# A change to a kernel

A Trainium2 kernel in raw Bass. Each change is traced through the code before it is run; then its result is given, and at the end why.

## The inputs

From the reference program:

~~~python
kernel_name = 'mk_seq_postln_d2_jaxref_r8_f668f7'
~~~

The reference program's inputs, by name, type and shape:

~~~text
L0_attn_inp: float32 [16, 256, 128]
L0_attn_W_in: float32 [128, 512]
L0_attn_conv_w: float32 [4, 1, 256]
L0_attn_conv_b: float32 [256]
L0_attn_W_x: float32 [256, 32]
L0_attn_W_dt: float32 [256, 256]
L0_attn_b_dt: float32 [256]
L0_attn_W_out: float32 [256, 128]
L0_attn_A: float32 [256, 16]
L0_attn_D: float32 [256]
L0_ffn_w_gate: float32 [352, 128]
L0_ffn_w_up: float32 [352, 128]
L0_ffn_w_down: float32 [128, 352]
L1_attn_Wq: float32 [128, 128]
L1_attn_Wk: float32 [128, 128]
L1_attn_Wv: float32 [128, 128]
L1_attn_Wo: float32 [128, 128]
L1_attn_lambda_q1: float32 [8]
L1_attn_lambda_k1: float32 [8]
L1_attn_lambda_q2: float32 [8]
L1_attn_lambda_k2: float32 [8]
L1_attn_ln_w: float32 [16]
L1_attn_ln_b: float32 [16]
L1_ffn_k0: bool [256, 512]
L1_ffn_k1: bool [512, 512]
L1_ffn_k2: bool [512, 128]
L1_ffn_s0: float32 []
L1_ffn_s1: float32 []
L1_ffn_s2: float32 []
~~~

## The kernel

This version passes the check below. Parts that the changes do not touch are left out, as marked.

~~~python
import math
from contextlib import ExitStack
import concourse.bass as bass
from concourse import mybir
ALU = mybir.AluOpType
ACT = mybir.ActivationFunctionType
AX = mybir.AxisListType
F32 = mybir.dt.float32
BF16 = mybir.dt.bfloat16
I32 = mybir.dt.int32
U8 = mybir.dt.uint8
P = 128
BATCH, SEQ, DM = 16, 256, 128
TILES = BATCH * SEQ // P
GT = 4
GTOK = GT * P
GROUPS = TILES // GT
DI, NS, TAPS = 256, 16, 4
CH = DI // P
LN_EPS = 1e-5
def layout(sizes):
    at, out = 0, {}
    for name, n in sizes:
        out[name] = (at, at + n)
# ... lines 25 to 32 stand in the diff
FFN_N = 2 * 3 * DM + HID
ATT_COLS, ATT_N = layout([
    ("wqkv", 5 * DM), ("wo", DM), ("cos", 2 * DM), ("sin", 2 * DM), ("lam", 32), ("lnwc", 1), ("lnbc", 1),
])
# ... lines 37 to 39 left out
KB_N = (2 + 4) * 512 + 4 * DM
X_BLOCKS = GT * DM // QB
EARLY_N = MAMBA_N + FFN_N + (2 + QB) * (FFN_N // QB) + (2 + 4 * QB) * X_BLOCKS
LATE_N = 13056
LAMBDA_INIT = 0.8 - 0.6 * math.exp(-0.3 * 12)
def wait(eng, sem, value):
    if not (isinstance(value, int) and value <= 0):
        eng.wait_ge(sem, value)
# ... lines 48 to 70 left out
def layer_norm_stats(dve, nc, r, stats, mv, veps, chain, base):
    tiles = r.shape[1]
    for j in range(tiles):
        last = nc.vector.bn_stats(stats[:, j, :], r[:, j, :])
    last.then_inc(chain, 1)
    dve.wait_ge(chain, base + 1)
    nc.vector.tensor_copy(veps[:, 0:1], stats[:, 0, 0:1])
    for j in range(tiles):
        last = nc.vector.bn_aggr(mv[:, j, :], stats[:, j, :])
    last.then_inc(chain, 1)
    dve.wait_ge(chain, base + 2)
def normalize_tiles(nc, out, r, mv, rstd, done):
    for j in range(r.shape[1]):
        last = nc.vector.tensor_scalar(out[:, j, :], r[:, j, :], mv[:, j, 0:1], rstd[:, j:j + 1],
                                       ALU.subtract, ALU.mult)
    last.then_inc(done, 1)
class Quant:
    def __init__(self, sb, sem, name, nb, inplace=None):
        self.nb = nb
        self.scale = sb(name + "_scale", [P, nb])
# ... lines 91 to 98 left out
def quant_scale(nc, dve, k, q, src, m):
# ... lines 100 to 103 left out
    nc.vector.tensor_reduce(q.scale[:], src, AX.X, ALU.max, apply_absolute_value=True).then_inc(q.front, 1)
    dve.wait_ge(q.front, b + 1)
    nc.vector.tensor_scalar(q.scale[:], q.scale[:], 1.0 / 6.0, 1e-12, ALU.mult, ALU.max).then_inc(q.front, 1)
    dve.wait_ge(q.front, b + 2)
    nc.vector.reciprocal(q.inv[:], q.scale[:]).then_inc(q.front, 1)
# ... lines 109 to 120 left out
def quant_middle(nc, pool, q, m):
    pool.wait_ge(q.front, 6 * m + 6)
    nc.gpsimd.tensor_tensor(q.q, q.xs, q.magic[:], ALU.add).then_inc(q.middle, 1)
# ... lines 124 to 129 left out
def ffn_blocks(k, m):
    return k.x_all[:, bass.ds(GT * m, GT), :].rearrange("p a (b e) -> p (a b) e", e=QB)
def mamba_phase(nc, k):
    UNITS = CH * NS
    RA, RD, RH, RS = 4, 8, 8, 4
    LAG = 4
    NQ, QS = 4, NS // 4
    POOL_C = [c == 1 and s * 9 % 16 < 9 for s in range(NS) for c in range(CH)]
    SKIP_AT = 14
    ctx = ExitStack()
    with ctx:
        def sb(name, shape, dt=F32):
            return ctx.enter_context(nc.sbuf_tensor("m_" + name, shape, dt))
        def ps(name, shape, dt=F32):
            return ctx.enter_context(nc.psum_tensor("m_" + name, shape, dt))
        def sem(name):
            return ctx.enter_context(nc.semaphore("m_" + name))
        def col(name):
            a, b = MAMBA_COLS[name]
            return k.mprm[:, a:b]
        w_in, w_x, w_dt, w_out = col("w_in"), col("w_x"), col("w_dt"), col("w_out")
# ... lines 151 to 160 stand in the diff
        bcs = sb("bcs", [2 * NS, GTOK])
        sp_a = sb("sp_a", [P, CH, GTOK])
        sp_r = sb("sp_r", [P, CH, GTOK])
        delta = sb("delta", [P, 2, CH, GTOK])
        du = sb("du", [P, 2, CH, GTOK])
        Bt = sb("Bt", [P, NS, GTOK])
        Ct = sb("Ct", [P, NS, GTOK])
        dBu = sb("dBu", [P, RD, GTOK])
# ... lines 169 to 185 stand in the diff
        half_ready = sem("half_ready")
        rstd_step = sem("rstd_step")
        zeros_ready = sem("zeros_ready")
        center_ready = sem("center_ready")
        diag_ready = sem("diag_ready")
        wcent_done = sem("wcent_done")
        wk_ready = sem("wk_ready")
        wz_ready = sem("wz_ready")
# ... lines 194 to 196 left out
        u_ready = sem("u_ready")
        z_done = sem("z_done")
# ... lines 199 to 201 left out
        bc_took = sem("bc_took")
# ... lines 203 to 206 left out
        sp_step = sem("sp_step")
        delta_ready = sem("delta_ready")
# ... lines 209 to 211 left out
        scan_ready = sem("scan_ready")
        hcd_ready = sem("hcd_ready")
        hcp_ready = sem("hcp_ready")
# ... lines 215 to 223 stand in the diff
        def on_dve(n, i):
            return UNITS * n + i - on_pool(n, i)
        def dram_rows(m, row):
            return k.bcd[m % 2, row:row + QS, :].unsqueeze(0).broadcast_to([P, QS, GTOK])
        block = ctx.enter_context(nc.Block())
        @block.sync
        def _(sp):
            for m in range(GROUPS):
                sp.wait_ge(bc_took, m + 1)
                sp.dma_start(k.bcd[m % 2], bcs[:]).then_inc(bc_out, 16)
                sp.wait_ge(bc_out, 16 * (m + 1))
                for q in range(NQ):
                    last = 2 * QS * (q + 1)
                    wait(sp, drive_ready, UNITS * (m - 1) + last)
                    sp.dma_start(Bt[:, QS * q:QS * q + QS, :], dram_rows(m, QS * q)).then_inc(b_in[q], 16)
                    if m:
                        wait(sp, hcd_ready, on_dve(m - 1, last))
                        wait(sp, hcp_ready, on_pool(m - 1, last))
                    sp.dma_start(Ct[:, QS * q:QS * q + QS, :], dram_rows(m, NS + QS * q)).then_inc(c_in[q], 16)
        @block.vector
        def _(dve):
            def scan(n, i):
# ... lines 246 to 248 left out
                decay = dA[g % RA][:].rearrange("p a b -> p (a b)")
# ... lines 250 to 253 left out
                else:
                    out = decay
                nc.vector.tensor_tensor_scan(out, decay, dBu[:, g % RD], 0.0, ALU.mult, ALU.add).then_inc(scan_ready, 1)
# ... lines 257 to 265 left out
            def drive_factor(m, c):
                dve.wait_ge(delta_ready, CH * m + c + 1)
                nc.vector.tensor_tensor(du[:, m % 2, c], delta[:, m % 2, c], u[:, m % 2, c],
                                        ALU.mult).then_inc(du_ready, 1)
            def leave(m):
                dve.wait_ge(acc_done, UNITS * (m + 1))
# ... lines 272 to 299 stand in the diff
            quant_scale(nc, dve, k, k.qw, k.wts[:].rearrange("p (b e) -> p b e", e=QB), 0)
            quant_abs(nc, dve, k.qw, 0)
# ... lines 302 to 307 stand in the diff
                for i in range(UNITS):
                    if n < GROUPS:
                        scan(n, i)
                        if i and not POOL_C[i - 1]:
                            times_c(n, i - 1)
                    if i == 2 and n >= 1:
                        leave(n - 1)
                        if n == GROUPS:
# ... lines 316 to 325 stand in the diff
                    times_c(n, UNITS - 1)
            dve.wait_ge(norm_chain, GROUPS)
        @block.scalar
# ... lines 329 to 335 stand in the diff
                nc.scalar.activation(zraw[:, c], pp[c][:], ACT.Copy).then_inc(z_took, 1)
            def silus(m):
                for c in range(CH):
                    act.wait_ge(conv_done, CH * m + c + 1)
                    wait(act, y_step, CH * (m - 1))
                    nc.scalar.activation(u[:, m % 2, c], pp[c][:], ACT.Silu,
                                         bias=conv_b[:, c:c + 1]).then_inc(u_ready, 1)
            def gates(m):
                act.wait_ge(z_took, CH * m + CH)
                wait(act, y_step, CH * m)
                nc.scalar.activation(gate[:].rearrange("p a b -> p (a b)"), zraw[:].rearrange("p a b -> p (a b)"),
                                     ACT.Silu).then_inc(gate_ready, 1)
# ... lines 348 to 354 stand in the diff
                    act.wait_ge(dt_done, CH * m + c + 1)
                    wait(act, delta_ready, CH * (m - 1) + c + 1)
                    nc.scalar.activation(sp_r[:, c], src[:], ACT.Relu, bias=b_dt[:, c:c + 1]).then_inc(sp_step, 1)
                elif step == 1:
                    nc.scalar.activation(sp_a[:, c], src[:], ACT.Abs, bias=b_dt[:, c:c + 1]).then_inc(sp_step, 1)
                else:
                    act.wait_ge(sp_step, 7 * m + 3 * c + 2)
                    nc.scalar.activation(sp_a[:, c], sp_a[:, c], ACT.Exp, scale=-1.0).then_inc(sp_step, 1)
            def log(m):
                act.wait_ge(sp_step, 7 * m + 6)
                nc.scalar.activation(sp_a[:].rearrange("p a b -> p (a b)"), sp_a[:].rearrange("p a b -> p (a b)"),
                                     ACT.Ln, bias=1.0).then_inc(sp_step, 1)
            def decays(n, i):
                s, c = divmod(i, CH)
                g = UNITS * n + i
                if s == 0:
                    act.wait_ge(delta_ready, CH * n + c + 1)
                before = (n, i - RA) if i >= RA else (n - 1, UNITS + i - RA)
                if before[0] >= 0 and not POOL_C[before[1]]:
                    act.wait_ge(hcd_ready, on_dve(before[0], before[1] + 1))
                    nc.scalar.activation(dA[g % RA][:, :, 0:1], zero[:], ACT.Copy)
                else:
                    wait(act, scan_ready, g - RA + 1)
# ... lines 378 to 393 stand in the diff
                if i == 23:
# ... lines 395 to 409 stand in the diff
            for n in range(GROUPS):
                for i in range(UNITS):
                    decays(n, i)
                    if n + 1 < GROUPS:
# ... lines 414 to 422 stand in the diff
            def sum_delta(m, c):
                pool.wait_ge(sp_step, 7 * m + 7)
                nc.gpsimd.tensor_tensor(delta[:, m % 2, c], sp_a[:, c], sp_r[:, c], ALU.add).then_inc(delta_ready, 1)
# ... lines 426 to 435 left out
            def times_c(n, i):
                s = i // CH
                g = UNITS * n + i
                pool.wait_ge(scan_ready, g + 1)
                pool.wait_ge(c_in[s // QS], 16 * (n + 1))
# ... lines 441 to 462 stand in the diff
                    if n < GROUPS and i % CH == 0:
                        drive(n, i // CH)
                    a, b = (n, i - LAG) if i >= LAG else (n - 1, UNITS + i - LAG)
                    if 0 <= a < GROUPS and POOL_C[b]:
                        times_c(a, b)
                    if i in (26, 27) and n + 1 < GROUPS:
                        sum_delta(n + 1, i - 26)
# ... lines 470 to 476 stand in the diff
                return nc.tensor.matmul(out, lhsT, rhs, start=start, stop=stop)
            def turn_x(m):
                wait(pe, z_took, CH * (m - 1) + 1)
                for j in range(GT):
                    last = nc.tensor.transpose(pp[0][:, P * j:P * j + P], k.x_all[:, GT * m + j, :], ident)
# ... lines 482 to 506 stand in the diff
                              c == 0, c == CH - 1)
                last.then_inc(dt_done, 1)
            def accumulate(n, i):
                s, c = divmod(i, CH)
                g = UNITS * n + i
                if POOL_C[i]:
                    pe.wait_ge(hcp_ready, on_pool(n, i + 1))
                else:
# ... lines 515 to 556 stand in the diff
                step(0, i)
            pe.wait_ge(diag_ready, CH)
            for n in range(GROUPS + 1):
                for i in range(UNITS):
                    if n < GROUPS:
                        accumulate(n, i)
                    if n + 1 < GROUPS:
# ... lines 564 to 566 left out
def ffn_phase(nc, k):
    HB, XB = HID // QB, DM // QB
# ... lines 569 to 574 left out
    sb = k.late.take
    def sem(name):
        return k.ctx.enter_context(nc.semaphore("f_" + name))
# ... lines 578 to 590 left out
    var = sb("var", [P, GT])
    eps = sb("eps", [P, GT])
    veps = sb("veps", [P, GT])
    rstd = sb("rstd", [P, GT])
# ... lines 595 to 624 left out
    var_ready = sem("var_ready")
    const_ready = sem("const_ready")
    rstd_step = sem("rstd_step")
    rstd_ready = sem("rstd_ready")
    norm_chain = sem("norm_chain")
# ... lines 630 to 633 left out
    def sync(sp):
        sp.dma_start(k.identb[:], k.identb_dram).then_inc(k.identb_loaded, 16)
        sp.dma_start(k.aprm[:], k.aprm_dram).then_inc(k.aprm_loaded, 16)
        sp.dma_start(k.kb[:], k.kbits_dram).then_inc(k.kbits_loaded, 16)
        sp.dma_start(k.scl[:], k.scl_dram).then_inc(k.kbits_loaded, 16)
# ... lines 639 to 641 left out
        for dst, src in [(t[STACK:MAX_ROW], zeros.broadcast_to([n, ATT_RING, w])) for t in (k.qs, k.ks)] + [
                (k.ks[MAX_ROW:MAX_ROW + 3], ones.broadcast_to([3, ATT_RING, w]))]:
            sp.dma_start(dst.rearrange("p r m t -> p r (m t)"), src).then_inc(k.const_loaded, 16)
            k.const_loads += 1
        for slot in range(ATT_RING):
            sp.dma_start(k.vx[:, slot].rearrange("p t h c -> p t (h c)"),
                         k.vrow_dram.unsqueeze(1).broadcast_to([P, SEQ // P, HEADS * 32])).then_inc(k.const_loaded, 16)
# ... lines 649 to 652 left out
    def vector(dve):
# ... lines 654 to 679 left out
        def back_x(m):
# ... lines 681 to 683 left out
            scale = x_scale if m else qx.scale[:]
            nc.vector.tensor_tensor(qx.out, qx.q, scale.unsqueeze(2).broadcast_to([P, NXB, QB]),
                                    ALU.mult).then_inc(x_back, 1)
        def scale_h(m):
            b = 5 * m
            src = hid[:].rearrange("p a (b e) -> p (a b) e", e=QB)
            scale = h_scale[m % 2]
            dve.wait_ge(hid_ready, GT * m + GT)
            wait(dve, h_back, m - 1)
            nc.vector.tensor_reduce(scale, src, AX.X, ALU.max, apply_absolute_value=True).then_inc(h_step, 1)
            dve.wait_ge(h_step, b + 1)
            nc.vector.tensor_scalar(scale, scale, 1.0 / 6.0, 1e-12, ALU.mult, ALU.max).then_inc(h_step, 1)
            dve.wait_ge(h_step, b + 2)
            nc.vector.reciprocal(h_inv, scale).then_inc(h_step, 1)
# ... lines 698 to 712 left out
        nc.vector.memset(eps[:], LN_EPS).then_inc(const_ready, 1)
# ... lines 714 to 740 left out
    def gpsimd(pool):
        pool.wait_ge(const_ready, 1)
        def step(n):
            m = n - 3
            if has(m):
                pool.wait_ge(var_ready, m + 1)
                nc.gpsimd.tensor_tensor(veps[:], var[:], eps[:], ALU.add).then_inc(rstd_step, 1)
                pool.wait_ge(rstd_step, m + 1)
                wait(pool, norm_chain, m)
                nc.gpsimd.tensor_tensor(rstd[:], veps[:], k.neg_half[:, 0:GT], ALU.pow).then_inc(rstd_ready, 1)
# ... lines 751 to 775 left out
    def scalar(act):
# ... lines 777 to 789 left out
        def squares(m):
            act.wait_ge(down_ready, GT * m + GT)
            wait(act, rstd_ready, m)
            for j in range(GT):
                last = nc.scalar.activation(square[:, j], dn[:, j], ACT.Square, scale=DM ** -0.5,
                                            accum_out=var[:, j:j + 1])
            last.then_inc(var_ready, 1)
        def normalize(m):
            act.wait_ge(rstd_ready, m + 1)
            for j in range(GT):
                last = nc.scalar.activation(k.x_all[:, GT * m + j, :], dn[:, j], ACT.Copy, scale=rstd[:, j:j + 1])
            last.then_inc(norm_chain, 1)
# ... lines 802 to 845 left out
    def tensor(pe):
        ident = k.ident[:]
# ... lines 848 to 879 left out
        def residual(m):
            if has(m):
                wait(pe, norm_chain, m)
                nc.tensor.matmul(k.bank[6][:], ident,
                                 k.x_all[:, GT * m:GT * m + GT, :].rearrange("p a b -> p (a b)"),
                                 start=True, stop=False)
# ... lines 886 to 925 left out
    f.silu_ready, f.hid_ready, f.h_copied, f.h_back, f.norm_chain = (
        silu_ready, hid_ready, h_copied, h_back, norm_chain)
    return f
def attention_phase(nc, k, f):
    NH, HD, MAPS, VW = HEADS, 8, 2 * HEADS, 16
    TS = SEQ // P
# ... lines 932 to 940 left out
    def sb(name, shape, dt=F32):
        return k.ctx.enter_context(nc.sbuf_tensor("a_" + name, shape, dt))
    late = k.late.take
    def sem(name):
        return k.ctx.enter_context(nc.semaphore("a_" + name))
# ... lines 946 to 950 left out
    wqkv, wo, cos, sin = (col(n) for n in ("wqkv", "wo", "cos", "sin"))
# ... lines 952 to 957 left out
    xT = sb("xT", [P, SEQ])
# ... lines 959 to 975 left out
    eps = sb("eps", [P, TS * NH])
    ms_eps = sb("ms_eps", [P, TS * NH])
    rms = sb("rms", [P, TS * NH])
    on = late("on", [P, TS, P])
    oT = late("oT", [P, SEQ])
    r = late("r", [P, TS, P])
    stats = sb("stats", [P, TS, 6])
    mv = sb("mv", [P, TS, 2])
    veps = sb("veps", [P, TS])
    rstd = sb("rstd", [P, TS])
    nmean = sb("nmean", [P, TS])
    shift = sb("shift", [P, TS])
# ... lines 988 to 1028 left out
    r_ready = sem("r_ready")
    stat_chain = sem("stat_chain")
    rstd_ready = sem("rstd_ready")
    norm_step = sem("norm_step")
    norm_chain = sem("norm_chain")
# ... lines 1034 to 1062 left out
    def vector(dve):
# ... lines 1064 to 1130 left out
        def residual(m):
            wait(dve, norm_chain, m)
            dve.wait_ge(out_done, m + 1)
            nc.vector.tensor_tensor(r[:], k.x_all[:, bass.ds(TS * m, TS), :],
                                    ma[:, 0:SEQ].rearrange("p (a b) -> p a b", a=TS), ALU.add).then_inc(r_ready, 1)
            dve.wait_ge(r_ready, m + 1)
            layer_norm_stats(dve, nc, r, stats, mv, veps, stat_chain, 3 * m)
            nc.vector.tensor_scalar(veps[:], mv[:, :, 1], LN_EPS, None, ALU.add).then_inc(stat_chain, 1)
# ... lines 1139 to 1162 left out
    def gpsimd(pool):
# ... lines 1164 to 1189 left out
        def normalize(m):
            pool.wait_ge(stat_chain, 3 * m + 3)
            nc.gpsimd.tensor_tensor(rstd[:], veps[:], k.neg_half[:, 0:TS], ALU.pow).then_inc(norm_step, 1)
            nc.gpsimd.tensor_tensor(nmean[:], mv[:, :, 0], neg_one[:], ALU.mult).then_inc(norm_step, 1)
            pool.wait_ge(norm_step, 4 * m + 2)
            nc.gpsimd.tensor_tensor(shift[:], nmean[:], rstd[:], ALU.mult).then_inc(norm_step, 1)
            nc.gpsimd.tensor_tensor(scaled[:], r[:], rstd[:].unsqueeze(2).broadcast_to([P, TS, P]),
                                    ALU.mult).then_inc(norm_step, 1)
            pool.wait_ge(norm_step, 4 * m + 4)
            nc.gpsimd.tensor_tensor(k.x_all[:, bass.ds(TS * m, TS), :], scaled[:],
                                    shift[:].unsqueeze(2).broadcast_to([P, TS, P]), ALU.add).then_inc(norm_chain, 1)
# ... lines 1201 to 1286 left out
    def tensor(pe):
        ident = k.ident[:]
# ... lines 1289 to 1292 left out
        def mm(out, lhsT, rhs, start=True, stop=True):
            return nc.tensor.matmul(out, lhsT, rhs, start=start, stop=stop)
# ... lines 1295 to 1418 left out
    a.max_ready, a.exp_ready, a.left, a.oT_ready, a.r_ready, a.norm_chain = (
        max_ready, exp_ready, left, oT_ready, r_ready, norm_chain)
    return a
def mlp_phase(nc, k, att, out):
# ... lines 1423 to 1426 left out
    sb = k.early.take
    def sem(name):
        return k.ctx.enter_context(nc.semaphore("b_" + name))
# ... lines 1430 to 1448 left out
    stats = sb("stats", [P, GT, 6])
    mv = sb("mv", [P, GT, 2])
    veps = sb("veps", [P, GT])
    rstd = sb("rstd", [P, GT])
# ... lines 1453 to 1461 left out
    r_ready = sem("r_ready")
    stat_chain = sem("stat_chain")
    rstd_ready = sem("rstd_ready")
    norm_chain = sem("norm_chain")
# ... lines 1466 to 1482 left out
    def sync(sp):
        dst = out.rearrange("b (j p) d -> p (b j) d", p=P)
        def body(n, p):
            if has(n, -2):
                m = n - 2
                sp.wait_ge(norm_chain, m + 1)
                sp.dma_start(dst[:, bass.ds(GT * m, GT), :], k.x_all[:, bass.ds(GT * m, GT), :]).then_inc(stored, 16)
            yield
        return body
    def vector(dve):
        dve.wait_ge(k.kbits_loaded, 32)
        nc.vector.tensor_scalar(w01[:, 0:F], kb[:, F:2 * F], 2.0, -1.0, ALU.mult, ALU.add).then_inc(w_ready, 1)
        nc.vector.tensor_scalar(w0b[:], kb[:, 0:F], 2.0, -1.0, ALU.mult, ALU.add).then_inc(w_ready, 1)
# ... lines 1496 to 1503 left out
        def body(n, p):
            if has(n, 2):
                wait(dve, x_turned, n + 2)
                dve.wait_ge(att.norm_chain, 2 * (n + 3) if isinstance(n, int) and n < 2 else BATCH)
                nc.vector.tensor_scalar(xin[:], k.x_all[:, bass.ds(GT * (n + 2), GT), :], 1.0, None,
                                        ALU.mult).then_inc(x_ready, 1)
            if isinstance(n, int) and n == -2:
                nc.vector.tensor_scalar(w01[:, F:], kb[:, 2 * F:], 2.0, -1.0, ALU.mult, ALU.add).then_inc(w_ready, 1)
            for i in range(len(TILES_OF_BLOCK)):
# ... lines 1513 to 1522 left out
                if i == 6 and has(n, -2):
                    m = n - 2
                    dve.wait_ge(rstd_ready, m + 1)
                    normalize_tiles(nc, k.x_all[:, bass.ds(GT * m, GT), :], r, mv, rstd, norm_chain)
                if i == 0 and has(n, -2):
                    m = n - 2
                    wait(dve, norm_chain, m)
                    dve.wait_ge(out_done, m + 1)
                    nc.vector.scalar_tensor_tensor(
                        out=r[:].rearrange("p a b -> p (a b)"), in0=op[:].rearrange("p a b -> p (a b)"),
                        scalar=scl[:, 2:3], in1=k.x_all[:, bass.ds(GT * m, GT), :].rearrange("p a b -> p (a b)"),
                        op0=ALU.mult, op1=ALU.add).then_inc(r_ready, 1)
                if i == 3 and has(n, -2):
                    m = n - 2
                    dve.wait_ge(r_ready, m + 1)
                    layer_norm_stats(dve, nc, r, stats, mv, veps, stat_chain, 3 * m)
                    nc.vector.tensor_scalar(veps[:], mv[:, :, 1], LN_EPS, None, ALU.add).then_inc(stat_chain, 1)
                yield
        return body
    def gpsimd(pool):
        def body(n, p):
            for i in range(len(TILES_OF_BLOCK)):
                if i == 4 and has(n, -2):
                    pool.wait_ge(stat_chain, 3 * (n - 2) + 3)
                    nc.gpsimd.tensor_tensor(rstd[:], veps[:], k.neg_half[:, 0:GT], ALU.pow).then_inc(rstd_ready, 1)
# ... lines 1548 to 1556 left out
    def scalar(act):
        act.wait_ge(w_ready, 3)
        def high(tile):
            s, m, p, c, at = tile
            if s is H1:
                act.wait_ge(h1_done, at + 1)
                wait(act, H1.rest_ready, at - H1.ring + 1)
                nc.scalar.activation(full_tile(H1, c), gp[c % 2][:], ACT.Relu,
                                     scale=scl2[:, 0:1]).then_inc(H1.full_ready, 1)
                wait(act, h2_done, FC * (m - 1))
            elif s is X:
                act.wait_ge(x_turned, m + 1)
                wait(act, X.rest_ready, m)
                nc.scalar.activation(full_tile(X, c), tp[:], ACT.Copy).then_inc(X.full_ready, 1)
# ... lines 1571 to 1574 left out
            nc.scalar.activation(part_tile(s, p, c, 0), full_tile(s, c), ACT.Copy).then_inc(s.high_ready, 1)
        def middle(tile):
            s, m, p, c, at = tile
            act.wait_ge(s.rest_ready, at + 1)
            nc.scalar.activation(part_tile(s, p, c, 1), rest_tile(s, c), ACT.Copy).then_inc(s.middle_ready, 1)
# ... lines 1580 to 1589 left out
    def tensor(pe):
        pe.wait_ge(w_ready, 4)
        pe.wait_ge(att.max_ready, 2 * HEADS * BATCH)
        ident = k.ident[:]
        def mm(out, lhsT, rhs, start=True, stop=True):
            return nc.tensor.matmul(out, lhsT, rhs, start=start, stop=stop)
# ... lines 1596 to 1616 left out
        def layer3(m, p):
            pe.wait_ge(H2.low_ready, FC * m + FC)
            if isinstance(m, int) and m == 0:
                pe.wait_ge(att.r_ready, BATCH)
            wait(pe, r_ready, m)
# ... lines 1622 to 1662 left out
def build(nc, io, out):
    ctx = ExitStack()
    with ctx:
        k = Ctx()
        k.ctx = ctx
        def sb(name, shape, dt=F32):
            return ctx.enter_context(nc.sbuf_tensor(name, shape, dt))
        k.x_all = sb("x_all", [P, TILES, DM])
        k.neg_half = sb("neg_half", [P, 32])
        k.ident = sb("ident", [P, P])
        k.identb = sb("identb", [P, P], BF16)
        k.center = sb("center", [P, P])
        k.early = Arena(sb("early", [P, EARLY_N])[:])
        k.mprm = k.early.take("mprm", [P, MAMBA_N])
        k.wts = k.early.take("wts", [P, FFN_N])
        def sem(name):
            return ctx.enter_context(nc.semaphore(name))
        k.qw = Quant(k.early.take, sem, "qw", FFN_N // QB, k.wts[:].rearrange("p (b e) -> p b e", e=QB))
        k.qx = Quant(k.early.take, sem, "qx", GT * DM // QB)
        k.bcd = nc.dram_tensor("bcd", [2, 2 * NS, GTOK], F32, kind="Internal").ap()
        k.parts = nc.dram_tensor("parts", [2, 3, P, SEQ], BF16, kind="Internal").ap()
# ... lines 1684 to 1698 stand in the diff
        k.aprm = sb("aprm", [P, ATT_N])
        k.kb = sb("kb", [P, KB_N], U8)
        k.scl = sb("scl", [P, 3])
        k.qs = sb("qs", [P, ATT_RING, 2 * HEADS, SEQ], BF16)
        k.ks = sb("ks", [P, ATT_RING, 2 * HEADS, SEQ], BF16)
        k.vx = sb("vx", [P, ATT_RING, SEQ // P, HEADS, 32])
        k.bank = [ctx.enter_context(nc.psum_tensor(f"bank{i}", [P, 512], F32)) for i in range(8)]
# ... lines 1706 to 1745 left out
        with nc.Block() as block:
            @block.sync
            def _(sp):
                parts(sp, f.sync, a.sync, b.sync)
                sp.wait_ge(b.stored, 16 * GROUPS)
# ... lines 1751 to 1762 left out
def kernel(**inputs):
# ... lines 1764 to 1770 left out
    def chunks(a):
        return a.reshape(-1, P, a.shape[-1]).transpose(1, 0, 2).reshape(P, -1)
# ... lines 1773 to 1776 left out
        return a
    m = "L0_attn_"
    mblocks = {
# ... lines 1780 to 1786 stand in the diff
        "skip": chunks(i[m + "D"].reshape(DI, 1)),
        "decay": chunks(i[m + "A"]),
    }
    fprm = np.zeros((P, FFN_N), np.float32)
    for n, name in enumerate(("w_gate", "w_up")):
        w = np.zeros((3 * P, DM), np.float32)
        w[0:HID] = i["L0_ffn_" + name]
        fprm[:, n * 3 * DM:(n + 1) * 3 * DM] = chunks(w)
    fprm[:, 6 * DM:] = i["L0_ffn_w_down"]
    a = "L1_attn_"
    def by_dim(w):
        return w.T.reshape(DM, 16, 8).transpose(0, 2, 1).reshape(DM, DM)
    def exchanged(w):
        return w.reshape(DM, 4, 2, 16)[:, :, ::-1].reshape(DM, DM)
    inv_freq = (1.0 / np.float32(10000.0) ** (np.arange(0, 8, 2, dtype=np.float32) / np.float32(8))).astype(np.float32)
    freqs = np.repeat(np.arange(SEQ, dtype=np.float32)[:, None] * inv_freq[None, :], 2, axis=1)
    sign = np.where(np.arange(8) % 2 == 0, np.float32(-1), np.float32(1))
    table = {n: np.repeat(f(freqs) * s, 16, axis=1) for n, f, s in (("cos", np.cos, 1), ("sin", np.sin, sign))}
    row = lambda v: np.tile(v.reshape(1, -1), (P, 1))
    ablocks = {
        "wqkv": np.concatenate([by_dim(i[a + "Wq"]), by_dim(i[a + "Wk"]), exchanged(by_dim(i[a + "Wq"])),
                                exchanged(by_dim(i[a + "Wk"])), i[a + "Wv"].T], axis=1),
# ... lines 1809 to 1831 left out
    io = {n: nc.dram_tensor("in_" + n, v.shape, _mybir.dt.from_np(v.dtype), kind="ExternalInput").ap()
# ... lines 1833 to 1837 left out
~~~

## The check

Each version is built for the chip and then run in the instruction-level simulator with its race detector on. The run must end, and the outputs must be finite and agree with the reference within bounds. A version can fail by a data race, a semaphore race, a deadlock, NaN or inf, wrong values, a read of memory that it has not written, or a refusal by the build. The simulator fills memory that was never written with NaN and refuses most reads of bytes that still belong to an earlier tile. The race detector takes semaphore waits and drains, with what follows from them, as order. Queue order serves between TensorE's matmuls and transposes, except in the row-tile case below; on another engine it does not order a compute instruction's write after an earlier compute instruction's read, whatever the distance. It also counts as data races, when nothing orders them, two engines on one PSUM bank and 32-partition quadrant, reads included; two matmuls from different row tiles of one tiling mode into one bank and quadrant; and two Pool instructions in which different Q7 cores both read or both write the same 16 partitions, the cores being counted from each operand's start partition. A wait on an engine's compute instruction covers its earlier compute instructions. Most reads of SBUF or PSUM bytes last written under another tensor's name are refused, padding included.

## Change 1, to the kernel above

~~~diff
--- before.py
+++ after.py
@@ -25,8 +25,8 @@
         at += n
     return out, at
 MAMBA_COLS, MAMBA_N = layout([
-    ("w_in", 2 * DI), ("w_x", CH * 2 * NS), ("w_dt", CH * DI), ("w_out", CH * DM),
-    ("conv_r", TAPS * DI), ("conv_b", CH), ("b_dt", CH), ("skip", CH), ("decay", CH * NS),
+    ("w_in", 2 * DI), ("conv_r", TAPS * DI), ("w_x", CH * 2 * NS), ("w_dt", CH * DI), ("w_out", CH * DM),
+    ("conv_b", CH), ("b_dt", CH), ("skip", CH), ("decay", CH * NS),
 ])
 HID = 352
 QB = 16
@@ -151,10 +151,11 @@
         conv_r, conv_b, b_dt, skip, decay = (col(x) for x in ("conv_r", "conv_b", "b_dt", "skip", "decay"))
         ident = k.ident[:]
         center = k.center
+        wo = sb("wo", [P, CH, DM])
         wk = sb("wk", [P, TAPS, DI])
         wz = sb("wz", [P, DI])
         diag = sb("diag", [P, CH, P])
-        xT = sb("xT", [P, 2, SEQ + 3])
+        xT = sb("xT", [P, 3, 2, SEQ + 3])
         zraw = sb("zraw", [P, CH, GTOK])
         gate = sb("gate", [P, CH, GTOK])
         u = sb("u", [P, 2, CH, GTOK])
@@ -169,17 +170,12 @@
         hS = sb("hS", [P, RS, GTOK])
         hC = sb("hC", [P, RH, GTOK])
         yg = sb("yg", [P, CH, GTOK])
-        r = sb("r", [P, GT, P])
-        stats = sb("stats", [P, GT, 6])
-        mv = sb("mv", [P, GT, 2])
+        var = sb("var", [P, GT])
         veps = sb("veps", [P, GT])
         rstd = sb("rstd", [P, GT])
-        nmean = sb("nmean", [P, GT])
-        shift = sb("shift", [P, GT])
-        spare = sb("spare", [P, 1])
         eps = sb("eps", [P, GT])
-        minus = sb("minus", [P, GT])
         zero = sb("zero", [P, 2, 1])
+        spare = sb("spare", [P, 2, 2])
         dA = [ps(f"dA{i}", [P, 2, SEQ]) for i in range(RA)]
         yac = [ps(f"yac{c}", [P, GTOK]) for c in range(CH)]
         pp = [ps(f"pp{i}", [P, GTOK]) for i in range(2)]
@@ -215,9 +211,10 @@
         acc_done = sem("acc_done")
         y_step = sem("y_step")
         out_ready = sem("out_ready")
-        r_ready = sem("r_ready")
-        stat_chain = sem("stat_chain")
-        shift_ready = sem("shift_ready")
+        wo_done = sem("wo_done")
+        wo_ready = sem("wo_ready")
+        var_ready = sem("var_ready")
+        rstd_ready = sem("rstd_ready")
         norm_chain = sem("norm_chain")
         def on_pool(n, i):
             return n * sum(POOL_C) + sum(POOL_C[:i])
@@ -272,28 +269,18 @@
                 dve.wait_ge(gate_ready, m + 1)
                 for c in range(CH):
                     nc.vector.tensor_tensor(yg[:, c], yac[c][:], gate[:, c], ALU.mult).then_inc(y_step, 1)
-            def residual(m):
-                dve.wait_ge(out_ready, m + 1)
-                wait(dve, norm_chain, m)
-                nc.vector.scalar_tensor_tensor(
-                    out=r[:].rearrange("p a b -> p (a b)"),
-                    in0=k.x_all[:, GT * m:GT * m + GT, :].rearrange("p a b -> p (a b)"), scalar=2.0,
-                    in1=pp[1][:], op0=ALU.mult, op1=ALU.add).then_inc(r_ready, 1)
-            def stat(m):
-                dve.wait_ge(r_ready, m + 1)
-                wait(dve, shift_ready, m)
-                layer_norm_stats(dve, nc, r, stats, mv, spare, stat_chain, 2 * m)
+            nc.vector.memset(zero[:], 0.0).then_inc(zeros_ready, 1)
             nc.vector.memset(xT[:], 0.0).then_inc(zeros_ready, 1)
-            nc.vector.memset(zero[:], 0.0).then_inc(zeros_ready, 1)
             dve.wait_ge(k.ident_loaded, 16)
             nc.vector.tensor_scalar(center[:], ident, -1.0 / DM, None, ALU.add).then_inc(center_ready, 1)
             for a in dA:
                 nc.vector.memset(a[:], 0.0).then_inc(zeros_ready, 1)
-            dve.wait_ge(k.mprm_loaded, 16)
-            dve.wait_ge(wz_ready, 1)
+            dve.wait_ge(k.conv_r_loaded, 16)
+            dve.wait_ge(wcent_done, 1)
             for t in range(TAPS):
                 nc.vector.tensor_tensor(wk[:, t], pp[1][:, 0:DI], conv_r[:, DI * t:DI * t + DI],
                                         ALU.mult).then_inc(wk_ready, 1)
+            dve.wait_ge(k.mprm_loaded, 16)
             for c in range(CH):
                 nc.vector.tensor_scalar(diag[:, c], ident, skip[:, c:c + 1], None, ALU.mult).then_inc(diag_ready, 1)
             dve.wait_ge(k.fprm_loaded, 16)
@@ -302,6 +289,8 @@
             quant_magic(nc, dve, k.qw, 0)
             quant_back(nc, dve, k.qw, 0)
             for c in range(CH):
+                dve.wait_ge(sp_step, 7)
+                nc.vector.tensor_tensor(delta[:, 0, c], sp_a[:, c], sp_r[:, c], ALU.add).then_inc(delta_ready, 1)
                 drive_factor(0, c)
             dve.wait_ge(k.x_loaded, 16)
             for n in range(GROUPS + 1):
@@ -316,10 +305,6 @@
                             quant_scale(nc, dve, k, k.qx, ffn_blocks(k, 0), 0)
                             quant_abs(nc, dve, k.qx, 0)
                             quant_magic(nc, dve, k.qx, 0)
-                    if i == 21 and n >= 1:
-                        residual(n - 1)
-                    if i == 23 and n >= 1:
-                        stat(n - 1)
                     if i in (27, 28) and n + 1 < GROUPS:
                         drive_factor(n + 1, i - 27)
                 if n < GROUPS and not POOL_C[UNITS - 1]:
@@ -329,7 +314,7 @@
         def _(act):
             def took_xT(m):
                 act.wait_ge(x_turned, m + 1)
-                nc.scalar.activation(xT[:, :, 1:SEQ + 1], pp[0][:].rearrange("p (a b) -> p a b", a=2),
+                nc.scalar.activation(xT[:, m % 3, :, 1:SEQ + 1], pp[0][:].rearrange("p (a b) -> p a b", a=2),
                                      ACT.Copy).then_inc(xT_ready, 1)
             def took_z(m, c):
                 act.wait_ge(z_done, CH * m + c + 1)
@@ -348,7 +333,7 @@
             def took_bc(m):
                 act.wait_ge(bc_done, m + 1)
                 wait(act, bc_out, 16 * m)
-                nc.scalar.activation(bcs[:], pp[0][0:2 * NS, :], ACT.Copy).then_inc(bc_took, 1)
+                nc.scalar.activation(bcs[:], (pp[0] if m else yac[0])[0:2 * NS, :], ACT.Copy).then_inc(bc_took, 1)
             def softplus(m, c, step):
                 src = pp[1 - c]
                 if step == 0:
@@ -378,16 +363,25 @@
                 nc.scalar.activation(dA[g % RA][:, :, 1:SEQ],
                                      delta[:, n % 2, c].rearrange("p (a b) -> p a b", a=2)[:, :, 1:SEQ],
                                      ACT.Exp, scale=decay[:, NS * c + s:NS * c + s + 1]).then_inc(decay_ready, 1)
+            def squares(m):
+                act.wait_ge(out_ready, m + 1)
+                wait(act, rstd_ready, m)
+                for j in range(GT):
+                    last = nc.scalar.activation(k.x_all[:, GT * m + j, :], pp[1][:, P * j:P * j + P], ACT.Square,
+                                                scale=DM ** -0.5, accum_out=var[:, j:j + 1])
+                last.then_inc(var_ready, 1)
             def normalize(m):
-                act.wait_ge(shift_ready, m + 1)
+                act.wait_ge(rstd_ready, m + 1)
                 for j in range(GT):
-                    last = nc.scalar.activation(k.x_all[:, GT * m + j, :], r[:, j, :], ACT.Identity,
-                                                scale=rstd[:, j:j + 1], bias=shift[:, j:j + 1])
+                    last = nc.scalar.activation(k.x_all[:, GT * m + j, :], pp[1][:, P * j:P * j + P], ACT.Copy,
+                                                scale=rstd[:, j:j + 1])
                 last.then_inc(norm_chain, 1)
             def step(m, i):
                 if i == 10:
                     silus(m)
-                if i == 14:
+                    if m == 0:
+                        table(ACT.Exp)
+                if i == (14 if m else 22):
                     took_bc(m)
                 if 16 <= i < 22:
                     softplus(m, (i - 16) // 3, (i - 16) % 3)
@@ -395,15 +389,22 @@
                     log(m)
                 if i == 25:
                     took_z(m, 0)
-                if i == 28:
-                    took_z(m, 1)
                 if i == 31 and m + 1 < GROUPS:
                     took_xT(m + 1)
+            def table(func):
+                nc.scalar.activation(spare[:, n_tables[0]], zero[:, :, 0], func)
+                n_tables[0] += 1
+            n_tables = [0]
             act.wait_ge(zeros_ready, 1)
+            table(ACT.Silu)
+            act.wait_ge(zeros_ready, 2)
             took_xT(0)
-            act.wait_ge(k.mprm_loaded, 16)
             act.wait_ge(wcent_done, 1)
+            act.wait_ge(wk_ready, TAPS)
             nc.scalar.activation(wz[:], pp[1][:, DI:2 * DI], ACT.Copy).then_inc(wz_ready, 1)
+            act.wait_ge(wo_done, 1)
+            nc.scalar.activation(wo[:], yac[0][:, 0:CH * DM].rearrange("p (c d) -> p c d", c=CH),
+                                 ACT.Copy, scale=0.5).then_inc(wo_ready, 1)
             act.wait_ge(zeros_ready, 2 + RA)
             for i in range(UNITS):
                 step(0, i)
@@ -414,9 +415,13 @@
                         step(n + 1, i)
                     if i == 6:
                         gates(n)
-                    if i == 4 and n >= 2:
-                        normalize(n - 2)
-            normalize(GROUPS - 2)
+                    if i == 1:
+                        took_z(n, 1)
+                    if i == 24 and n >= 1:
+                        squares(n - 1)
+                    if i == 30 and n >= 1:
+                        normalize(n - 1)
+            squares(GROUPS - 1)
             normalize(GROUPS - 1)
         @block.gpsimd
         def _(pool):
@@ -441,22 +446,16 @@
                 wait(pool, acc_done, g - RH + 1)
                 nc.gpsimd.tensor_tensor(hC[:, g % RH], hS[:, on_pool(n, i) % RS], Ct[:, s],
                                         ALU.mult).then_inc(hcp_ready, 1)
-            def shifts(m):
-                pool.wait_ge(stat_chain, 2 * m + 2)
-                nc.gpsimd.tensor_tensor(veps[:], mv[:, :, 1], eps[:], ALU.add).then_inc(rstd_step, 1)
-                nc.gpsimd.tensor_tensor(nmean[:], mv[:, :, 0], minus[:], ALU.mult).then_inc(rstd_step, 1)
-                pool.wait_ge(rstd_step, 3 * m + 1)
+            def rstds(m):
+                pool.wait_ge(var_ready, m + 1)
+                nc.gpsimd.tensor_tensor(veps[:], var[:], eps[:], ALU.add).then_inc(rstd_step, 1)
+                pool.wait_ge(rstd_step, m + 1)
                 wait(pool, norm_chain, m)
-                nc.gpsimd.tensor_tensor(rstd[:], veps[:], k.neg_half[:, 0:GT], ALU.pow).then_inc(rstd_step, 1)
-                pool.wait_ge(rstd_step, 3 * m + 3)
-                nc.gpsimd.tensor_tensor(shift[:], nmean[:], rstd[:], ALU.mult).then_inc(shift_ready, 1)
+                nc.gpsimd.tensor_tensor(rstd[:], veps[:], k.neg_half[:, 0:GT], ALU.pow).then_inc(rstd_ready, 1)
             nc.gpsimd.memset(k.neg_half[:], -0.5).then_inc(half_ready, 1)
-            nc.gpsimd.memset(eps[:], LN_EPS).then_inc(half_ready, 1)
-            nc.gpsimd.memset(minus[:], -1.0).then_inc(half_ready, 1)
-            pool.wait_ge(half_ready, 3)
+            nc.gpsimd.memset(eps[:], LN_EPS / 4).then_inc(half_ready, 1)
+            pool.wait_ge(half_ready, 2)
             quant_middle(nc, pool, k.qw, 0)
-            for c in range(CH):
-                sum_delta(0, c)
             pool.wait_ge(k.x_loaded, 16)
             for n in range(GROUPS + 1):
                 for i in range(UNITS):
@@ -470,7 +469,7 @@
                     if n == GROUPS and i == 28:
                         quant_middle(nc, pool, k.qx, 0)
                     if i == 29 and n >= 1:
-                        shifts(n - 1)
+                        rstds(n - 1)
         @block.tensor
         def _(pe):
             def mm(out, lhsT, rhs, start=True, stop=True):
@@ -482,25 +481,31 @@
                 last.then_inc(x_turned, 1)
             def conv(m, c):
                 pe.wait_ge(xT_ready, m + 1)
+                if m == 0 and c == 1:
+                    pe.wait_ge(wz_ready, 1)
                 wait(pe, z_took, CH * m)
                 for t in range(TAPS):
-                    last = mm(pp[c][:], wk[:, t, P * c:P * c + P], xT[:, :, t:t + SEQ], t == 0, t == TAPS - 1)
+                    last = mm(pp[c][:], wk[:, t, P * c:P * c + P], xT[:, m % 3, :, t:t + SEQ], t == 0, t == TAPS - 1)
                 last.then_inc(conv_done, 1)
             def z_proj(m, c):
                 if c == 0:
                     pe.wait_ge(sp_step, 7 * m + 5)
                 else:
                     pe.wait_ge(sp_step, 7 * m + 2)
-                    wait(pe, r_ready, m - 1)
-                mm(pp[c][:], wz[:, P * c:P * c + P], xT[:, :, 1:SEQ + 1]).then_inc(z_done, 1)
+                    wait(pe, norm_chain, m - 1)
+                mm(pp[c][:], wz[:, P * c:P * c + P], xT[:, m % 3, :, 1:SEQ + 1]).then_inc(z_done, 1)
             def bc_proj(m):
                 pe.wait_ge(u_ready, CH * m + CH)
+                if m == 0:
+                    pe.wait_ge(wo_ready, 1)
                 for c in range(CH):
-                    last = mm(pp[0][0:2 * NS, :], w_x[:, 2 * NS * c:2 * NS * c + 2 * NS], u[:, m % 2, c],
+                    last = mm((pp[0] if m else yac[0])[0:2 * NS, :], w_x[:, 2 * NS * c:2 * NS * c + 2 * NS], u[:, m % 2, c],
                               c == 0, c == CH - 1)
                 last.then_inc(bc_done, 1)
             def dt_proj(m, mc):
-                if mc:
+                if m == 0:
+                    pe.wait_ge(u_ready, CH)
+                elif mc:
                     pe.wait_ge(bc_took, m + 1)
                 for c in range(CH):
                     last = mm(pp[1 - mc][:], w_dt[:, DI * c + P * mc:DI * c + P * mc + P], u[:, m % 2, c],
@@ -515,42 +520,51 @@
                     pe.wait_ge(hcd_ready, on_dve(n, i + 1))
                 if s == 0:
                     wait(pe, y_step, CH * (n - 1) + c + 1)
+                    if n == 0 and c == 0:
+                        pe.wait_ge(bc_took, 1)
                 if i in (SKIP_AT, SKIP_AT + 1):
                     mm(yac[c][:], diag[:, c], u[:, n % 2, c], False, False)
                 mm(yac[c][:], ident, hC[:, g % RH], s == 0, s == NS - 1).then_inc(acc_done, 1)
             def project_out(m):
                 pe.wait_ge(y_step, CH * m + CH)
                 pe.wait_ge(sp_step, 7 * min(m + 2, GROUPS - 1) + 2)
+                pe.wait_ge(wo_ready, 1)
                 for j in range(GT):
+                    a, b = divmod(P * j, SEQ)
+                    mm(pp[1][:, P * j:P * j + P], xT[:, m % 3, a, b + 1:b + 1 + P], center[:], True, False)
                     for c in range(CH):
-                        last = mm(pp[1][:, P * j:P * j + P], yg[:, c, P * j:P * j + P],
-                                  w_out[:, P * c:P * c + P], c == 0, c == CH - 1)
+                        last = mm(pp[1][:, P * j:P * j + P], yg[:, c, P * j:P * j + P], wo[:, c], False, c == CH - 1)
                 last.then_inc(out_ready, 1)
             def step(m, i):
                 if i == 0:
                     conv(m, 0)
                 if i == 2:
                     conv(m, 1)
-                if i == 8:
+                if i == 8 and m:
                     bc_proj(m)
                 if i == 10:
                     dt_proj(m, 0)
                 if i == 12:
                     dt_proj(m, 1)
+                if i == 14 and m == 0:
+                    bc_proj(m)
                 if i == 19:
                     z_proj(m, 0)
-                if i == 21:
+                if i == 27:
                     z_proj(m, 1)
                 if i == 26 and m + 1 < GROUPS:
                     turn_x(m + 1)
             pe.wait_ge(k.x0_loaded, 16)
             pe.wait_ge(k.ident_loaded, 16)
             turn_x(0)
-            pe.wait_ge(k.mprm_loaded, 16)
+            pe.wait_ge(k.w_in_loaded, 16)
             pe.wait_ge(center_ready, 1)
             mm(pp[1][:], center[:], w_in).then_inc(wcent_done, 1)
+            pe.wait_ge(k.mprm_loaded, 16)
+            for c in range(CH):
+                last = mm(yac[0][:, DM * c:DM * c + DM], w_out[:, P * c:P * c + P], center[:])
+            last.then_inc(wo_done, 1)
             pe.wait_ge(wk_ready, TAPS)
-            pe.wait_ge(wz_ready, 1)
             for i in range(UNITS):
                 if i == 26:
                     pe.wait_ge(k.x_loaded, 16)
@@ -1684,15 +1698,17 @@
         k.fprm_dram, k.aprm_dram, k.kbits_dram, k.scl_dram, k.fill_dram, k.vrow_dram, k.identb_dram = (
             io[n] for n in ("fprm", "aprm", "kbits", "scl", "fill", "vrow", "identb"))
         (k.x0_loaded, k.x_loaded, k.mprm_loaded, k.ident_loaded, k.identb_loaded, k.fprm_loaded, k.aprm_loaded,
-         k.kbits_loaded, k.const_loaded) = (ctx.enter_context(nc.semaphore(n + "_loaded"))
-                            for n in ("x0", "x", "mprm", "ident", "identb", "fprm", "aprm", "kbits", "const"))
+         k.kbits_loaded, k.const_loaded, k.w_in_loaded, k.conv_r_loaded) = (ctx.enter_context(nc.semaphore(n + "_loaded"))
+                            for n in ("x0", "x", "mprm", "ident", "identb", "fprm", "aprm", "kbits", "const", "w_in", "conv_r"))
         with nc.Block() as block:
             @block.sync
             def _(sp):
                 x = io["x"].rearrange("b (j p) d -> p (b j) d", p=P)
                 sp.dma_start(k.x_all[:, 0:GT], x[:, 0:GT]).then_inc(k.x0_loaded, 16)
                 sp.dma_start(k.ident[:], io["ident"]).then_inc(k.ident_loaded, 16)
-                sp.dma_start(k.mprm[:], io["mprm"]).then_inc(k.mprm_loaded, 16)
+                for (a, b), loaded in ((MAMBA_COLS["w_in"], k.w_in_loaded), (MAMBA_COLS["conv_r"], k.conv_r_loaded),
+                                       ((MAMBA_COLS["conv_r"][1], MAMBA_N), k.mprm_loaded)):
+                    sp.dma_start(k.mprm[:, a:b], io["mprm"][:, a:b]).then_inc(loaded, 16)
                 sp.dma_start(k.wts[:], k.fprm_dram).then_inc(k.fprm_loaded, 16)
                 sp.dma_start(k.x_all[:, GT:], x[:, GT:]).then_inc(k.x_loaded, 16)
         mamba_phase(nc, k)
@@ -1780,7 +1796,7 @@
         "w_in": i[m + "W_in"],
         "w_x": chunks(i[m + "W_x"]),
         "w_dt": chunks(i[m + "W_dt"]),
-        "w_out": chunks(i[m + "W_out"]),
+        "w_out": i[m + "W_out"].T,
         "conv_r": np.tile(i[m + "conv_w"].reshape(1, TAPS * DI), (P, 1)),
         "conv_b": chunks(i[m + "conv_b"].reshape(DI, 1)),
         "b_dt": chunks(i[m + "b_dt"].reshape(DI, 1)),
~~~

### Trace

1. Hunks in order.
- `MAMBA_COLS`: `conv_r` moves behind `w_in`; `MAMBA_N` keeps its value.
- SBUF: `wo` added and `xT` given 3 slots; `r`, `stats`, `mv`, `nmean`, `shift`, `minus` dropped; `var` and a larger `spare` added.
- Semaphores: three removed; `wo_done`, `wo_ready`, `var_ready`, `rstd_ready`, `w_in_loaded`, `conv_r_loaded` added.
- DVE: `residual` and `stat` gone; `zero` memset first; `wk` waits `wcent_done`; DVE forms `delta` for group 0.
- Act: `squares` and new `normalize` read `pp[1]`; `took_z(n,1)` moves to i=1 of the next trip; `took_bc(0)` reads `yac[0]`; two `table` calls.
- Pool: `rstds` replaces `shifts`.
- PE: `wo` product in `yac[0]`, `bc_proj(0)` in `yac[0]` at i=14, residual through `center`, `z_proj(m,1)` at i=27.
- Load of `mprm` split in three; host `w_out` transposed.

2. Space. Fixed: `x_all` 16384, `early` 6898 floats = 27592 (2406 + 1120 + 1260 + 2112), `neg_half` 128, `ident` 512, `identb` 256, `center` 512: 45384. Mamba: `wo` 1024, `wk` 4096, `wz` 1024, `diag` 1024, `xT` 3·2·259·4 = 6216, `zraw` and `gate` 8192, `u` 8192, `bcs` 2048, `sp_a` and `sp_r` 8192, `delta` and `du` 16384, `Bt` and `Ct` 65536, `dBu` 16384, `hS` 8192, `hC` 16384, `yg` 4096: 166984. Small ones: 88. Total 212456. The Trainium skill's SBUF page leaves about 208 KiB after the descriptor scratch, so only a few hundred bytes remain. Rounding each tensor to 32 bytes adds 128. It fits, narrowly. PSUM stays at 4+2+2 = 8 banks.

3. Values. `w_out` holds W_out.T, [128,256]; `mm(yac[0][:, DM*c...], w_out[:, P*c...], center[:])` gives W_out chunk c times center, and Act scales it by 0.5. `project_out` adds x·center, so `pp[1]` is half the centred 2x+y. Variance is a quarter; `LN_EPS / 4` matches; `Square` with scale `DM ** -0.5` sums to the variance. Slice for j: (a,b) = (0,0),(0,128),(1,0),(1,128), offset +1, which is where `took_xT` puts x. Values hold. Does host packing follow the new column order? The packer's lines are left out.

4. Startup. `zeros_ready` 1 covers `zero`, read by `table(ACT.Silu)`; 2 covers `xT` before `took_xT(0)`. `spare` has two rows for two calls. `wcent` waits `w_in_loaded` and `center_ready`. DVE reads `pp[1]` for `wk`; Act reads it only after `wk_ready` 4, so the bank is not shared. `conv(0,1)` waits `wz_ready`. Act's own `mprm_loaded` wait is removed: it reads `conv_b` after `conv_done`, and PE waited `mprm_loaded` before any conv. Ordered.

5. `yac[0]`. PE writes the wo product; its c=1 `start` clears the bank's bits, but the c=0 group is finished. Act reads after `wo_done`; `bc_proj(0)` waits `wo_ready`; `took_bc(0)` reads at step 22; `accumulate(0,0)` waits `bc_took` 1. `dt_proj(0,·)` waits `u_ready` 2, which covers both silu reads of `pp`. Closed.

6. `delta_ready` from two engines. DVE gives 1 and 2 after `sp_step` 7. Pool's first increment is `sum_delta(1,0)` at n=0, i=26, after `sp_step` 14. Act reaches group 1's softplus only after decays(0,0) and (0,1) waited 1 and 2. Increments 3 and 4 cannot meet the earlier waits.

7. `xT` slots. In trip n, Act i=31 writes slot (n+2)%3 = (n-1)%3, which `project_out(n-1)` read. Act's `squares(n-1)` at i=24 waited `out_ready` n. Closed, for n=1 as for n=5; n=6 has no `took_xT(8)`.

8. `pp[1]` through trip n: conv, silu, dt, softplus, `project_out(n-1)`, `squares`, `normalize`, then `z_proj(n+1,1)`, which waits `norm_chain` n. That is exactly `normalize(n-1)`. `took_z(n+1,1)` reads at i=1 of the next trip, and `conv(n+2,1)` waits `z_took`. Is `project_out(6)` at n=7 ordered after `took_z(7,1)`? Its `sp_step` 51 comes from n=6, too early. But `accumulate(7,i)` waits `hcd_ready`, behind scans that need Act's decays(7,i) issued after i=1. The scan's `decay_ready` wait is in left-out lines; the increment is printed, and nothing else can order `dA`. The call's line is left out too; the old `z_proj` at 21 needing `r_ready` puts it around or before there, and needing `sp_step` from Act's step 17 makes an early place impractical. For `project_out(7)`, `y_step` 16 follows scan(7,31), whose decay Act issues after `normalize(6)` at i=30. Ordered.

9. Statistics. `squares` writes x_all group m as scratch; `turn_x(m)` read it before `out_ready`. `normalize` rewrites it after `rstd_ready`, which follows `var_ready`: the WAW is ordered. `squares(m)` waits `rstd_ready` m, so `var` and `veps` are free; `rstd` waits `norm_chain` m. `rstd_step` m+1 counts one per group. DVE lost its `norm_chain` waits with `residual`: does its quant read of group 0 at n=8 stay ordered? `leave(7)` waits `gate_ready` 8, issued by Act at n=7, after `normalize(0)` in n=1. A wait covers earlier ones.

10. Deadlock. PE accumulate(n,27) is a Pool unit (13·9%16 = 5), produced at Pool i=31. Pool's `rstds` at 29 waits Act i=24, which waits `project_out`, before PE 27. `z_proj(n+1,1)` then waits Act i=30; decays(n,28..30) need units 24..26, whose hC slots need accumulations up to 18 only. No cycle. PE `conv(n+1,0)` at i=0 waits Act i=1: decays(n,0) and (n,1) need units 28 and 29 of trip n-1, already accumulated. `took_z(n,1)` waits `z_proj(n,1)`, finished after `normalize(n-2)` in trip n-1. PE 26 `turn_x(n+2)` needs `z_took` 2n+3 from Act i=25. The tail `squares(7)`, Pool `rstds(7)` at n=8, `normalize(7)` is a straight chain.

11. `zraw`: `took_z(m,·)` rewrites it after `z_done`, behind `sp_step` 7m+2 or later, which Act issued after `gates(m-1)` at i=6. Ordered. `Copy` with a `rstd` column scale and `Square` with `accum_out` are the forms the ffn phase already builds.

12. Weighing. No fault is found on any schedule. The riskiest access is PE's reuse of `pp[1]` by `z_proj(m,1)` after Act's new double read, closed by `wait(pe, norm_chain, m - 1)`. The residual risks are the narrow SBUF margin, the unseen packer and the unseen `project_out` call. The forecast is a pass.

Verdict before the run: it passes the check (chance of passing: 83 in 100).

### Result

The version passed the check. It also gave the right result on a Trainium2 chip.

## Why change 1 passed

A near version failed with a semaphore race:

~~~text
SemaphoreRace: PE (I-3506) waits for semaphore $110 mprm_loaded >= 16, which can be met by SP (I-54) (incremented it to 16) and also by SP (I-56) (incremented it to 48): on hardware the wait may pass after either.
~~~

From that version to this one:

~~~diff
--- before.py
+++ after.py
@@ -276,10 +276,10 @@
             for a in dA:
                 nc.vector.memset(a[:], 0.0).then_inc(zeros_ready, 1)
-            dve.wait_ge(k.mprm_loaded, 32)
+            dve.wait_ge(k.conv_r_loaded, 16)
             dve.wait_ge(wcent_done, 1)
             for t in range(TAPS):
                 nc.vector.tensor_tensor(wk[:, t], pp[1][:, 0:DI], conv_r[:, DI * t:DI * t + DI],
                                         ALU.mult).then_inc(wk_ready, 1)
-            dve.wait_ge(k.mprm_loaded, 48)
+            dve.wait_ge(k.mprm_loaded, 16)
             for c in range(CH):
                 nc.vector.tensor_scalar(diag[:, c], ident, skip[:, c:c + 1], None, ALU.mult).then_inc(diag_ready, 1)
@@ -558,8 +558,8 @@
             pe.wait_ge(k.ident_loaded, 16)
             turn_x(0)
-            pe.wait_ge(k.mprm_loaded, 16)
+            pe.wait_ge(k.w_in_loaded, 16)
             pe.wait_ge(center_ready, 1)
             mm(pp[1][:], center[:], w_in).then_inc(wcent_done, 1)
-            pe.wait_ge(k.mprm_loaded, 48)
+            pe.wait_ge(k.mprm_loaded, 16)
             for c in range(CH):
                 last = mm(yac[0][:, DM * c:DM * c + DM], w_out[:, P * c:P * c + P], center[:])
@@ -1699,6 +1699,6 @@
             io[n] for n in ("fprm", "aprm", "kbits", "scl", "fill", "vrow", "identb"))
         (k.x0_loaded, k.x_loaded, k.mprm_loaded, k.ident_loaded, k.identb_loaded, k.fprm_loaded, k.aprm_loaded,
-         k.kbits_loaded, k.const_loaded) = (ctx.enter_context(nc.semaphore(n + "_loaded"))
-                            for n in ("x0", "x", "mprm", "ident", "identb", "fprm", "aprm", "kbits", "const"))
+         k.kbits_loaded, k.const_loaded, k.w_in_loaded, k.conv_r_loaded) = (ctx.enter_context(nc.semaphore(n + "_loaded"))
+                            for n in ("x0", "x", "mprm", "ident", "identb", "fprm", "aprm", "kbits", "const", "w_in", "conv_r"))
         with nc.Block() as block:
             @block.sync
@@ -1707,6 +1707,7 @@
                 sp.dma_start(k.x_all[:, 0:GT], x[:, 0:GT]).then_inc(k.x0_loaded, 16)
                 sp.dma_start(k.ident[:], io["ident"]).then_inc(k.ident_loaded, 16)
-                for a, b in ((0, MAMBA_COLS["w_in"][1]), MAMBA_COLS["conv_r"], (MAMBA_COLS["conv_r"][1], MAMBA_N)):
-                    sp.dma_start(k.mprm[:, a:b], io["mprm"][:, a:b]).then_inc(k.mprm_loaded, 16)
+                for (a, b), loaded in ((MAMBA_COLS["w_in"], k.w_in_loaded), (MAMBA_COLS["conv_r"], k.conv_r_loaded),
+                                       ((MAMBA_COLS["conv_r"][1], MAMBA_N), k.mprm_loaded)):
+                    sp.dma_start(k.mprm[:, a:b], io["mprm"][:, a:b]).then_inc(loaded, 16)
                 sp.dma_start(k.wts[:], k.fprm_dram).then_inc(k.fprm_loaded, 16)
                 sp.dma_start(k.x_all[:, GT:], x[:, GT:]).then_inc(k.x_loaded, 16)
~~~

The place most easily broken is the split load of `k.mprm`: three DMAs now fill what one filled, and PE and DVE each start on a part. The version gives every part its own semaphore: `for (a, b), loaded in ((MAMBA_COLS["w_in"], k.w_in_loaded), (MAMBA_COLS["conv_r"], k.conv_r_loaded),` with the rest on `k.mprm_loaded`. Each receives one increment of 16, so each wait for 16 has one possible source.

The near version put all three on `mprm_loaded` and waited for 16, 32 and 48. The message shows PE's wait `>= 16` met by SP (I-54) or by SP (I-56), which had brought it to 48. PE's first wait there, ahead of `mm(pp[1][:], center[:], w_in)`, is the likely one; the message does not name the line. The Trainium skill's page "DMA: Bandwidth & Descriptors" gives the reason: DMAs in flight finish in no fixed order, and shared counts can fill from a later transfer, so 16 does not prove that `w_in` landed.

The reuse of `pp[1]` also holds: `wait(pe, norm_chain, m - 1)` keeps `z_proj(m, 1)` behind both Act reads of group m-2.

The trace in hindsight. The forecast was right. No single step decided it: steps 4 to 10 closed the bank and slot reuse, with step 8 on `pp[1]` the main one. The split load got little: step 4 names `w_in_loaded` and `mprm_loaded` but never asks whether three transfers could share a count, and `conv_r_loaded` is only listed in step 1. Step 4's "PE waited `mprm_loaded` before any conv. Ordered" is true for `conv_b`, which lies in the third part. The sums hold: 45384 + 166984 + 88 = 212456, leaving a few hundred bytes of about 208 KiB. Step 2 is false in one number: rounding each tensor to 32 bytes adds 152, not 128, since `early` at 27592 bytes also gains 24; the total still fits. Step 3 left the packer open and step 8 partly rested on the unseen `project_out` call and scan wait; the pass and the chip run settle the values, and the pass the race doubt under the checker.

To carry over. When one DMA is split so that consumers can start on its parts, check that each part has its own completion semaphore, or that each later part's increment is ordered after the wait or after the increments the wait counts, since otherwise a lower count on a shared one can be met by a later part.
